# A change to a kernel

A Trainium2 kernel in raw Bass for eight cores. Each change is traced through the code before it is run; then its result is given, and at the end why.

## The inputs

From the reference program:

~~~python
kernel_name = 'mk_seq_postln_d1_jaxref_1024_d87385'
def setup_inputs(seed: int = 0):
    np.random.seed(seed)
    _w = jnp.asarray
    def _L0_attn_setup():
        import jax, jax.numpy as jnp
        import numpy as np
        SEQ_LEN = 2048
        DIM_EMB = 1024
        DIM_K = 1024
        DIM_V = 1024
        BATCH = 4
        key = jax.random.key(seed)
        kx, kq, kk, kv, ko = jax.random.split(key, 5)
        s = DIM_EMB ** (-0.5)
        return {'x': jax.random.normal(kx, (BATCH, SEQ_LEN, DIM_EMB), dtype=jnp.float32), 'Wq': jax.random.normal(kq, (DIM_EMB, DIM_K), dtype=jnp.float32) * s, 'Wk': jax.random.normal(kk, (DIM_EMB, DIM_K), dtype=jnp.float32) * s, 'Wv': jax.random.normal(kv, (DIM_EMB, DIM_V), dtype=jnp.float32) * s, 'Wo': jax.random.normal(ko, (DIM_V, DIM_V), dtype=jnp.float32) * DIM_V ** (-0.5)}
    _L0_attn_in = _L0_attn_setup()
    def _L0_ffn_setup():
        import jax, jax.numpy as jnp
        import numpy as np
        DIM = 1024
        HIDDEN = 3072
        SCALE = 1.0 / 127.0
        def _dequant(w_int, dtype):
            return w_int.astype(dtype) * jnp.asarray(SCALE, dtype)
        key = jax.random.key(seed)
        k_x, k_g, k_u, k_d = jax.random.split(key, 4)
        x = jax.random.normal(k_x, (4, 2048, DIM), dtype=jnp.float32)
        w_gate = jax.random.randint(k_g, (HIDDEN, DIM), -127, 128, dtype=jnp.int32)
        w_up = jax.random.randint(k_u, (HIDDEN, DIM), -127, 128, dtype=jnp.int32)
        w_down = jax.random.randint(k_d, (DIM, HIDDEN), -127, 128, dtype=jnp.int32)
        return {'x': x, 'w_gate': w_gate, 'w_up': w_up, 'w_down': w_down}
    _L0_ffn_in = _L0_ffn_setup()
    _d = {
        "L0_attn_x": _L0_attn_in["x"],
        "L0_attn_Wq": _L0_attn_in["Wq"],
        "L0_attn_Wk": _L0_attn_in["Wk"],
        "L0_attn_Wv": _L0_attn_in["Wv"],
        "L0_attn_Wo": _L0_attn_in["Wo"],
        "L0_ffn_w_gate": _L0_ffn_in["w_gate"],
        "L0_ffn_w_up": _L0_ffn_in["w_up"],
        "L0_ffn_w_down": _L0_ffn_in["w_down"],
    }
    _x0 = _d["L0_attn_x"]
    _d["L0_attn_x"] = jax.random.normal(jax.random.fold_in(jax.random.key(seed), 1), (16, 2048, 1024), dtype=_x0.dtype)
    del _x0
    return _d
~~~

## The kernel

This version passes the check below. Lines that stand in the diff are not repeated here, as marked.

~~~python
# ... lines 1 to 17 stand in the diff
H = 3072
NT = S // P
ND = D // P
NH = H // P
# ... lines 22 to 209 stand in the diff
    xt_d = nc.dram_tensor("xt", [SEQ_PER_CORE, NG, P, ND, 512], F32, kind="ExternalInput")
    wqt_d = nc.dram_tensor("wqt", [ND, P, D], F32, kind="ExternalInput")
    wkt_d = nc.dram_tensor("wkt", [ND, P, D], F32, kind="ExternalInput")
    wvt_d = nc.dram_tensor("wvt", [ND, P, D], F32, kind="ExternalInput")
    wo_d = nc.dram_tensor("wo", [ND, P, D], F32, kind="ExternalInput")
    wgu_d = nc.dram_tensor("wgu", [NH, P, 2, ND, P], I32, kind="ExternalInput")
    wdt_d = nc.dram_tensor("wdt", [NH // 4, P, 4, D], I32, kind="ExternalInput")
    out_d = nc.dram_tensor("out", [SEQ_PER_CORE, S, D], F32, kind="ExternalOutput")
# ... lines 218 to 496 stand in the diff
    nb = x.shape[0]
    xt = np.ascontiguousarray(x.reshape(nb, NG, 512, ND, P).transpose(0, 1, 4, 3, 2))
    wqt = np.ascontiguousarray(np.asarray(L0_attn_Wq, dtype=np.float32).T).reshape(ND, P, D)
    wkt = np.ascontiguousarray(np.asarray(L0_attn_Wk, dtype=np.float32).T).reshape(ND, P, D)
    wvt = np.ascontiguousarray(np.asarray(L0_attn_Wv, dtype=np.float32).T).reshape(ND, P, D)
    wo = np.ascontiguousarray(np.asarray(L0_attn_Wo, dtype=np.float32)).reshape(ND, P, D)
    wg = np.asarray(L0_ffn_w_gate, dtype=np.int32).reshape(NH, P, ND, P).transpose(0, 3, 2, 1)
    wu = np.asarray(L0_ffn_w_up, dtype=np.int32).reshape(NH, P, ND, P).transpose(0, 3, 2, 1)
# ... lines 505 to 511 stand in the diff
        in_maps.append({"x": x[q], "xt": xt[q], "wqt": wqt, "wkt": wkt, "wvt": wvt, "wo": wo,
                        "wgu": wgu, "wdt": wdt})
# ... lines 514 to 519 stand in the diff
~~~

## The check

Each version is built for the chip and then run in the instruction-level simulator with its race detector on. The run must end, and the outputs must be finite and agree with the reference within bounds. A version can fail by a data race, a semaphore race, a deadlock, NaN or inf, wrong values, a read of memory that it has not written, or a refusal by the build. The simulator fills memory that was never written with NaN and refuses most reads of bytes that still belong to an earlier tile. The race detector takes semaphore waits and drains, with what follows from them, as order. Queue order serves between TensorE's matmuls and transposes, except in the row-tile case below; on another engine it does not order a compute instruction's write after an earlier compute instruction's read, whatever the distance. It also counts as data races, when nothing orders them, two engines on one PSUM bank and 32-partition quadrant, reads included; two matmuls from different row tiles of one tiling mode into one bank and quadrant; and two Pool instructions in which different Q7 cores both read or both write the same 16 partitions, the cores being counted from each operand's start partition. A wait on an engine's compute instruction covers its earlier compute instructions. Most reads of SBUF or PSUM bytes last written under another tensor's name are refused, padding included.

## Change 1, to the kernel above

~~~diff
--- before.py
+++ after.py
@@ -1,17 +1,13 @@
-import bisect
 import numpy as np
-import ml_dtypes
 import concourse.bass as bass
 import concourse.mybir as mybir
 from concourse.bass_utils import run_bass_kernel_spmd
 F32 = mybir.dt.float32
 BF16 = mybir.dt.bfloat16
 I32 = mybir.dt.int32
-U8 = mybir.dt.uint8
 AF = mybir.ActivationFunctionType
 ALU = mybir.AluOpType
 AX = mybir.AxisListType
-NPBF = ml_dtypes.bfloat16
 P = 128
 S = 2048
 D = 1024
@@ -22,188 +18,22 @@
 NG = NT // 4
 SEQ_PER_CORE = 2
 N_CORES = 8
+NU = SEQ_PER_CORE * NT
+NB = SEQ_PER_CORE * NG
 INV_SQRT_DK = 1.0 / 32.0
 DEQ = 1.0 / 127.0
 EPS = 1e-5
-BLOCK_METHOD = {"pe": "tensor", "act": "scalar", "dve": "vector", "pool": "gpsimd", "sp": "sync"}
-class _Op:
-    __slots__ = ("i", "eng", "fn", "deps", "name", "flag", "dma_key", "sem_id", "val", "know")
-    def __init__(self, i, eng, fn, deps, name, dma_key):
-        self.i, self.eng, self.fn, self.deps, self.name, self.dma_key = i, eng, fn, deps, name, dma_key
-        self.flag = False
-        self.sem_id = None
-        self.val = None
-        self.know = None
-class Builder:
-    def __init__(self, nc):
-        self.nc = nc
-        self.ops = []
-        self.lw = {}
-        self.rd = {}
-        self.name_keys = {}
-        self.alias_deps = {}
-        self.coarse_keys = set()
-    @staticmethod
-    def _key_name(k):
-        return k[0] if isinstance(k, tuple) else k
-    def op(self, eng, fn, reads=(), writes=(), name="", dma_key=None):
-        i = len(self.ops)
-        deps = set()
-        for r in reads:
-            if r in self.lw:
-                deps.add(self.lw[r])
-        for w in writes:
-            if w in self.lw:
-                deps.add(self.lw[w])
-            for r_ in self.rd.get(w, ()):
-                deps.add(r_)
-            ad = self.alias_deps.get(self._key_name(w))
-            if ad:
-                deps |= ad
-        deps.discard(i)
-        o = _Op(i, eng, fn, deps, name, dma_key)
-        self.ops.append(o)
-        for r in reads:
-            self.rd.setdefault(r, []).append(i)
-            self.name_keys.setdefault(self._key_name(r), set()).add(r)
-        for w in writes:
-            self.lw[w] = i
-            self.rd[w] = []
-            self.name_keys.setdefault(self._key_name(w), set()).add(w)
-        return i
-    def dma(self, queue, fn, reads=(), writes=(), key=None, name="", coarse=False):
-        if key is None:
-            key = "dq_" + queue
-        if coarse:
-            self.coarse_keys.add(key)
-        return self.op(queue, fn, reads, writes, name, dma_key=key)
-    def pending_ops_of(self, tensor_name):
-        out = set()
-        for k in self.name_keys.get(tensor_name, ()):
-            if k in self.lw:
-                out.add(self.lw[k])
-            out.update(self.rd.get(k, ()))
-        return out
-    def add_alias_deps(self, tensor_name, dep_ops):
-        if dep_ops:
-            self.alias_deps.setdefault(tensor_name, set()).update(dep_ops)
-    def finalize_and_emit(self, final_wait_keys=()):
-        nc = self.nc
-        ops = self.ops
-        for o in ops:
-            last = {}
-            kept = set()
-            for d in o.deps:
-                p = ops[d]
-                if p.dma_key is not None:
-                    kept.add(d)
-                elif not (p.eng == o.eng and p.eng in ("pe", "sp")):
-                    last[p.eng] = max(d, last.get(p.eng, -1))
-            o.deps = kept | set(last.values())
-            for d in last.values():
-                ops[d].flag = True
-        eng_sems = {}
-        dma_sems = {}
-        for o in ops:
-            if o.dma_key is not None:
-                if o.dma_key not in dma_sems:
-                    dma_sems[o.dma_key] = nc.alloc_semaphore(name=("sd_" + str(o.dma_key))[:30])
-            elif o.flag and o.eng not in eng_sems:
-                eng_sems[o.eng] = nc.alloc_semaphore(name="se_" + o.eng)
-        eng_counts = {}
-        dma_counts = {}
-        for o in ops:
-            if o.dma_key is not None:
-                c = dma_counts.get(o.dma_key, 0) + 16
-                dma_counts[o.dma_key] = c
-                o.sem_id = ("d", o.dma_key)
-                o.val = c
-            elif o.flag:
-                c = eng_counts.get(o.eng, 0) + 1
-                eng_counts[o.eng] = c
-                o.sem_id = ("e", o.eng)
-                o.val = c
-        key_idx = {}
-        for o in ops:
-            if o.dma_key in self.coarse_keys:
-                key_idx.setdefault(o.dma_key, []).append(o.i)
-        def eff_val(p, oi):
-            if p.dma_key in self.coarse_keys:
-                return 16 * bisect.bisect_left(key_idx[p.dma_key], oi)
-            return p.val
-        last_on_eng = {}
-        for o in ops:
-            know = dict(last_on_eng.get(o.eng, {}))
-            for d in sorted(o.deps):
-                p = ops[d]
-                if p.sem_id is None:
-                    continue
-                v = eff_val(p, o.i)
-                if know.get(p.sem_id, 0) < v:
-                    know[p.sem_id] = v
-                for k, v2 in p.know.items():
-                    if know.get(k, 0) < v2:
-                        know[k] = v2
-            o.know = know
-            last_on_eng[o.eng] = know
-        ops_by_eng = {}
-        for o in ops:
-            ops_by_eng.setdefault(o.eng, []).append(o)
-        n_waits = [0]
-        def emit_for(eng_key):
-            def body(eng):
-                know = {}
-                for o in ops_by_eng[eng_key]:
-                    for d in sorted(o.deps):
-                        p = ops[d]
-                        if p.sem_id is None:
-                            continue
-                        v = eff_val(p, o.i)
-                        if know.get(p.sem_id, 0) >= v:
-                            continue
-                        sem = dma_sems[p.sem_id[1]] if p.sem_id[0] == "d" else eng_sems[p.sem_id[1]]
-                        eng.wait_ge(sem, v)
-                        n_waits[0] += 1
-                        know[p.sem_id] = v
-                        for k, v2 in p.know.items():
-                            if know.get(k, 0) < v2:
-                                know[k] = v2
-                    ins = o.fn(eng)
-                    if o.sem_id is not None:
-                        ins.then_inc(dma_sems[o.sem_id[1]] if o.sem_id[0] == "d" else eng_sems[o.sem_id[1]],
-                                     16 if o.sem_id[0] == "d" else 1)
-                    for k, v2 in o.know.items():
-                        if know.get(k, 0) < v2:
-                            know[k] = v2
-                if eng_key == "sp":
-                    for k in final_wait_keys:
-                        if k in dma_counts and know.get(("d", k), 0) < dma_counts[k]:
-                            eng.wait_ge(dma_sems[k], dma_counts[k])
-            return body
-        with nc.Block() as block:
-            keys = set(ops_by_eng) | ({"sp"} if final_wait_keys else set())
-            for eng_key in keys:
-                ops_by_eng.setdefault(eng_key, [])
-                getattr(block, BLOCK_METHOD[eng_key])(emit_for(eng_key))
-        return {"n_ops": len(ops), "n_waits": n_waits[0],
-                "n_by_eng": {k: len(v) for k, v in ops_by_eng.items()}}
-class Layout:
-    def __init__(self, nc, b):
-        self.nc = nc
-        self.b = b
-        avail = nc.sbuf_bytes_remaining - 1024
-        backing = nc.alloc_sbuf_tensor("backing", [P, avail], U8)
-        self.base = nc.lookup_mloc(backing).addr
-        self.size = avail
-        self.spans = []
-    def place(self, name, off, shape, dtype):
-        nbytes = int(np.prod(shape[1:])) * mybir.dt.size(dtype)
-        assert off % 32 == 0 and off + nbytes <= self.size, (name, off, nbytes, self.size)
-        for other, o2, n2 in self.spans:
-            if off < o2 + n2 and o2 < off + nbytes:
-                self.b.add_alias_deps(name, self.b.pending_ops_of(other))
-        self.spans.append((name, off, nbytes))
-        return self.nc.alloc_sbuf_tensor_at(name, list(shape), dtype, offset=self.base + off)
+KB = 1024
+NXR = 3
+NXT = 6
+NV = 17
+NW0 = 10
+def q_index(G, m):
+    return m if G == 0 else step_index(4 * (G - 1) + m // 2) + m % 2
+def step_index(u):
+    return 8 + 4 * min(u, NU - 4) + 2 * max(u - (NU - 4), 0)
+def v_index(u, h):
+    return step_index(u) + (2 if u < NU - 4 else 0) + h
 def build_program():
     nc = bass.Bass("TRN2", target_bir_lowering=False)
     x_d = nc.dram_tensor("x", [SEQ_PER_CORE, S, D], F32, kind="ExternalInput")
@@ -218,279 +48,410 @@
     y_dram = nc.dram_tensor("ydram", [SEQ_PER_CORE * S, D], F32, kind="Internal")
     ybf_dram = nc.dram_tensor("ybf", [SEQ_PER_CORE * S, D], BF16, kind="Internal")
     PS = nc.alloc_psum_tensor("PS", [P, 4096], F32)
-    def bank(k, width=512, n=1):
-        return PS[:, k * 512:k * 512 + (width if n == 1 else n * 512)], [f"K{k + i}" for i in range(n)]
-    b = Builder(nc)
-    lay = Layout(nc, b)
-    KB = 1024
-    identb = lay.place("identb", 0, [P, P], BF16)
-    maskb = lay.place("maskb", 256, [P, P], BF16)
-    nmax = lay.place("nmax", 512, [P, 2], F32)
-    rs = lay.place("rs", 544, [P, 4], F32)
-    ri = lay.place("ri", 576, [P, 4], F32)
-    mhalf = lay.place("mhalf", 608, [P, 1], F32)
-    stats = lay.place("stats", 640, [P, 2, 2, 6], F32)
-    mv = lay.place("mv", 736, [P, 2, 2], F32)
-    ve = lay.place("ve", 768, [P, 2], F32)
-    rstd = lay.place("rstd", 800, [P, 2], F32)
-    NXR = 3
-    xr = [lay.place(f"xr{i}", 2 * KB + 4 * KB * i, [P, D], F32) for i in range(NXR)]
-    sg = [lay.place(f"sg{i}", 14 * KB + 2 * KB * i, [P, 512], F32) for i in range(2)]
-    NW0 = 10
-    W = {}
-    def place_w(hc, off):
-        W[hc] = lay.place(f"w{hc}", off, [P, 2, ND, P], BF16)
-    for hc in range(NW0):
-        place_w(hc, 18 * KB + 4 * KB * hc)
+    avail = nc.sbuf_bytes_remaining - 1024
+    backing = nc.alloc_sbuf_tensor("backing", [P, avail], mybir.dt.uint8)
+    base = nc.lookup_mloc(backing).addr
+    def at(name, off, shape, dtype):
+        return nc.alloc_sbuf_tensor_at(name, list(shape), dtype, offset=base + off)
+    def bank(k, width=512):
+        return PS[:, k * 512:k * 512 + width]
+    identb = at("identb", 0, [P, P], BF16)
+    maskb = at("maskb", 256, [P, P], BF16)
+    nmax = at("nmax", 512, [P, 2], F32)
+    rs = at("rs", 544, [P, 4], F32)
+    ri = at("ri", 576, [P, 4], F32)
+    mhalf = at("mhalf", 608, [P, 1], F32)
+    stats = at("stats", 640, [P, 2, 2, 6], F32)
+    mv = at("mv", 736, [P, 2, 2], F32)
+    ve = at("ve", 768, [P, 2], F32)
+    rstd = at("rstd", 800, [P, 2], F32)
+    xr = [at(f"xr{i}", 2 * KB + 4 * KB * i, [P, D], F32) for i in range(NXR)]
+    sg = [at(f"sg{i}", 14 * KB + 2 * KB * i, [P, 512], F32) for i in range(2)]
     R = 58 * KB
-    A = lay.place("A", R, [P, ND, D], BF16)
-    B = lay.place("B", R + 16 * KB, [P, ND, D], BF16)
-    wq = [lay.place(f"wq{i}", R + 32 * KB + 2 * KB * i, [P, D], BF16) for i in range(ND)]
-    wk = [lay.place(f"wk{i}", R + 130 * KB + 2 * KB * i, [P, D], BF16) for i in range(ND)]
-    wv = [lay.place(f"wv{i}", R + 96 * KB + 2 * KB * i, [P, D], BF16) for i in range(ND)]
-    wo = [lay.place(f"wo{i}", R + 112 * KB + 2 * KB * i, [P, D], BF16) for i in range(ND)]
-    NXT = 6
-    xT = [lay.place(f"xT{i}", R + 48 * KB + 8 * KB * i, [P, ND, 512], BF16) for i in range(NXT)]
-    def cast_load(name, dst, src):
-        b.dma("pool", lambda e: e.dma_start(out=dst, in_=src), writes=[(name,)], key=name)
-    def load_xt(G):
-        sl = G % NXT
-        cast_load(f"xT{sl}", xT[sl][:], xt_d.ap()[G // NG, G % NG])
-    def load_w(hc):
-        cast_load(f"w{hc}", W[hc][:], wgu_d.ap()[hc])
-    for i in range(ND):
-        cast_load(f"wq{i}", wq[i][:], wqt_d.ap()[i])
-        cast_load(f"wk{i}", wk[i][:], wkt_d.ap()[i])
-    for i in range(ND):
-        cast_load(f"wv{i}", wv[i][:], wvt_d.ap()[i])
-        cast_load(f"wo{i}", wo[i][:], wo_d.ap()[i])
-    for G in range(NG):
-        load_xt(G)
-    b.op("pool", lambda e: e.memset(mhalf[:], -0.5), writes=[("mhalf",)])
-    b.op("pool", lambda e: e.memset(identb[:], 0.0), writes=[("identb",)])
-    b.op("pool", lambda e: e.affine_select(out=identb[:], in_=identb[:], compare_op=ALU.not_equal,
-                                           fill=1.0, base=0, pattern=[[-1, P]], channel_multiplier=1),
-         reads=[("identb",)], writes=[("identb",)])
-    b.op("pool", lambda e: e.memset(maskb[:], 0.0), writes=[("maskb",)])
-    b.op("pool", lambda e: e.affine_select(out=maskb[:], in_=maskb[:], compare_op=ALU.is_ge,
-                                           fill=-1e30, base=0, pattern=[[-1, P]], channel_multiplier=1),
-         reads=[("maskb",)], writes=[("maskb",)])
-    load_xt(4)
-    load_xt(5)
-    for hc in range(NW0):
-        load_w(hc)
-    def mm(out, lhsT, rhs, start, stop, reads, keys):
-        b.op("pe", lambda e: e.matmul(out, lhsT, rhs, start=start, stop=stop), reads=reads, writes=keys)
-    def weight_product(lw, lname, rw, rname, dst, dname, scale):
-        for half in range(2):
-            for kc in range(ND):
+    A = at("A", R, [P, ND, D], BF16)
+    B = at("B", R + 16 * KB, [P, ND, D], BF16)
+    wq = [at(f"wq{i}", R + 32 * KB + 2 * KB * i, [P, D], BF16) for i in range(ND)]
+    wk = [at(f"wk{i}", R + 130 * KB + 2 * KB * i, [P, D], BF16) for i in range(ND)]
+    wv = [at(f"wv{i}", R + 96 * KB + 2 * KB * i, [P, D], BF16) for i in range(ND)]
+    wo = [at(f"wo{i}", R + 112 * KB + 2 * KB * i, [P, D], BF16) for i in range(ND)]
+    xT = [at(f"xT{i}", R + 48 * KB + 8 * KB * i, [P, ND, 512], BF16) for i in range(NXT)]
+    qT = [at(f"qT{i}", R + 32 * KB + 8 * KB * i, [P, ND, 512], BF16) for i in range(2)]
+    V = [at(f"v{i}", R + 96 * KB + 2 * KB * i, [P, D], BF16) for i in range(NV)]
+    E = [at(f"E{i}", R + 130 * KB + 4 * KB * i, [P, S], BF16) for i in range(2)]
+    ET = [at(f"ET{i}", R + 138 * KB + 4 * KB * i, [P, NT, P], BF16) for i in range(2)]
+    w_off = ([18 * KB + 4 * KB * i for i in range(NW0)] + [R + 4 * KB * i for i in range(4)]
+             + [R + 64 * KB + 4 * KB * i for i in range(4)] + [R + 96 * KB + 4 * KB * i for i in range(6)])
+    W = [at(f"w{i}", w_off[i], [P, 2, ND, P], BF16) for i in range(NH)]
+    wd_off = [48, 56, 80, 88, 130, 138]
+    wd = [at(f"wd{j}", R + wd_off[j] * KB, [P, 4, D], BF16) for j in range(6)]
+    yT = [at(f"yT{i}", R + o * KB, [P, ND, 512], BF16) for i, o in enumerate((32, 120))]
+    hT = [at(f"h{i}", R + (16 * KB + KB * i if i < 16 else 40 * KB + KB * (i - 16)), [P, 512], BF16)
+          for i in range(NH)]
+    def sem(name):
+        return nc.alloc_semaphore(name=name)
+    wq_in = [sem(f"wq_in{i}") for i in range(ND)]
+    wk_in = [sem(f"wk_in{i}") for i in range(ND)]
+    wv_in = [sem(f"wv_in{i}") for i in range(ND)]
+    wo_in = [sem(f"wo_in{i}") for i in range(ND)]
+    xt_in = [sem(f"xt_in{i}") for i in range(NXT)]
+    w_in = [sem(f"w_in{i}") for i in range(NH)]
+    wd_in = [sem(f"wd_in{i}") for i in range(6)]
+    xr_in = [sem(f"xr_in{i}") for i in range(NXR)]
+    yt_in = [sem(f"yt_in{i}") for i in range(2)]
+    et_in = [sem(f"et_in{i}") for i in range(2)]
+    y_out = [sem(f"y_out{i}") for i in range(NXR)]
+    yb_out = [sem(f"yb_out{i}") for i in range(NXR)]
+    o_out = [sem(f"o_out{i}") for i in range(NXR)]
+    pe_wp = sem("pe_wp")
+    pe_proj = sem("pe_proj")
+    pe_sc = sem("pe_sc")
+    pe_att = sem("pe_att")
+    pe_gu = sem("pe_gu")
+    pe_dn = sem("pe_dn")
+    act_wp = sem("act_wp")
+    act_proj = sem("act_proj")
+    act_exp = sem("act_exp")
+    act_silu = sem("act_silu")
+    dve_wp = sem("dve_wp")
+    dve_nmax = sem("dve_nmax")
+    dve_ri = sem("dve_ri")
+    dve_res = sem("dve_res")
+    dve_st = sem("dve_st")
+    dve_mv = sem("dve_mv")
+    dve_nrm = sem("dve_nrm")
+    dve_h = sem("dve_h")
+    pool_const = sem("pool_const")
+    pool_ve = sem("pool_ve")
+    pool_rstd = sem("pool_rstd")
+    def y_stores(u):
+        return 16 * (u // NXR + 1)
+    def out_stores(v):
+        return 16 * (v // NXR + 1)
+    def pe_program(e):
+        for p in range(2):
+            lw, rw = (wq, wk) if p == 0 else (wv, wo)
+            l_in, r_in = (wq_in, wk_in) if p == 0 else (wv_in, wo_in)
+            for half in range(2):
+                for kc in range(ND):
+                    if half == 0:
+                        e.wait_ge(l_in[kc], 16)
+                        e.wait_ge(r_in[kc], 16)
+                    for i in range(4):
+                        for h in range(2):
+                            if kc == 0 and p + half > 0:
+                                e.wait_ge(dve_wp if h else act_wp, (2 * p + half - 1) * 4 + i + 1)
+                            c = (half * 4 + i) * P
+                            mm = e.matmul(bank(2 * i + h), lw[kc][:, c:c + P], rw[kc][:, h * 512:(h + 1) * 512],
+                                          start=kc == 0, stop=kc == ND - 1)
+                            if kc == ND - 1:
+                                mm.then_inc(pe_wp, 1)
+        def project_q(G, m):
+            n = q_index(G, m)
+            if m == 0:
+                e.wait_ge(xt_in[G % NXT], 16 * (G // NXT + 1))
+            if n == 0:
+                e.wait_ge(act_wp, 16)
+                e.wait_ge(dve_wp, 16)
+            if n >= 2:
+                e.wait_ge(act_proj, n - 1)
+            for dc in range(ND):
+                mm = e.matmul(bank(4 + (n + 1) % 2), A[:, dc, m * P:(m + 1) * P], xT[G % NXT][:, dc, :],
+                              start=dc == 0, stop=dc == ND - 1)
+            mm.then_inc(pe_proj, 1)
+        def project_v(u):
+            c = (u % 4) * P
+            for h in range(2):
+                n = v_index(u, h)
+                e.wait_ge(act_proj, n - 1)
+                for dc in range(ND):
+                    mm = e.matmul(bank(4 + (n + 1) % 2), xT[(u // 4) % NXT][:, dc, c:c + P],
+                                  B[:, dc, h * 512:(h + 1) * 512], start=dc == 0, stop=dc == ND - 1)
+                mm.then_inc(pe_proj, 1)
+        def scores(u):
+            s, t = divmod(u, NT)
+            g, j = divmod(t, 4)
+            q = qT[(u // 4) % 2]
+            e.wait_ge(act_proj, q_index(u // 4, ND - 1) + 1)
+            if u == 0:
+                e.wait_ge(pool_const, 2)
+            else:
+                e.wait_ge(act_exp, u)
+            for c in range(g + 1):
+                w = 512 if c < g else (j + 1) * P
+                for dc in range(ND):
+                    mm = e.matmul(bank(c, w), q[:, dc, j * P:(j + 1) * P], xT[(4 * s + c) % NXT][:, dc, 0:w],
+                                  start=dc == 0, stop=dc == ND - 1)
+                    if c == g and dc == 0:
+                        e.matmul(PS[:, c * 512 + j * P:c * 512 + (j + 1) * P], identb[:], maskb[:],
+                                 start=False, stop=False)
+            mm.then_inc(pe_sc, 1)
+        def attend(u):
+            s, t = divmod(u, NT)
+            e.wait_ge(et_in[u % 2], 16 * (u // 2 + 1))
+            e.wait_ge(act_proj, v_index(u, 1) + 1)
+            if u > 0:
+                e.wait_ge(dve_res, u)
+            for h in range(2):
+                for k in range(t + 1):
+                    mm = e.matmul(bank(6 + h), ET[u % 2][:, k, :], V[(s * NT + k) % NV][:, h * 512:(h + 1) * 512],
+                                  start=k == 0, stop=k == t)
+            mm.then_inc(pe_att, 1)
+        for m in range(ND):
+            project_q(0, m)
+        for u in range(NU):
+            if u // 4 + 1 < NB:
+                project_q(u // 4 + 1, 2 * (u % 4))
+                project_q(u // 4 + 1, 2 * (u % 4) + 1)
+            project_v(u)
+            scores(u)
+            if u > 0:
+                attend(u - 1)
+        attend(NU - 1)
+        for n in range(NB):
+            e.wait_ge(yt_in[n % 2], 16 * (n // 2 + 1))
+            for hc in range(NH):
+                g = n * NH + hc
+                if n == 0:
+                    e.wait_ge(w_in[hc], 16)
+                for k in range(2):
+                    if g < 2:
+                        e.wait_ge(act_exp, NU)
+                    else:
+                        e.wait_ge(dve_h if k else act_silu, g - 1)
+                    for dc in range(ND):
+                        mm = e.matmul(bank(2 * (hc % 2) + k), W[hc][:, k, dc, :], yT[n % 2][:, dc, :],
+                                      start=dc == 0, stop=dc == ND - 1)
+                    mm.then_inc(pe_gu, 1)
+            for i in range(4):
+                v = 4 * n + i
+                p0 = 4 + 2 * (v % 2)
+                e.wait_ge(dve_h, (n + 1) * NH)
+                if v < 2:
+                    e.wait_ge(dve_res, NU)
+                    e.wait_ge(act_proj, v_index(NU - 1, 1) + 1)
+                else:
+                    e.wait_ge(dve_res, NU + v - 1)
+                for hc in range(NH):
+                    if v == 0 and hc % 4 == 0:
+                        e.wait_ge(wd_in[hc // 4], 16)
+                    for h in range(2):
+                        mm = e.matmul(bank(p0 + h), hT[hc][:, i * P:(i + 1) * P],
+                                      wd[hc // 4][:, hc % 4, h * 512:(h + 1) * 512],
+                                      start=hc == 0, stop=hc == NH - 1)
+                mm.then_inc(pe_dn, 1)
+    def act_program(e):
+        for p in range(2):
+            dst = A if p == 0 else B
+            for half in range(2):
                 for i in range(4):
-                    for h in range(2):
-                        ap, kk = bank(2 * i + h)
-                        c = (half * 4 + i) * P
-                        mm(ap, lw[kc][:, c:c + P], rw[kc][:, h * 512:(h + 1) * 512], kc == 0, kc == ND - 1,
-                           [(f"{lname}{kc}",), (f"{rname}{kc}",)], kk)
+                    e.wait_ge(pe_wp, (2 * p + half) * 8 + 2 * i + 1)
+                    e.activation(dst[:, half * 4 + i, 0:512], bank(2 * i), AF.Copy,
+                                 scale=INV_SQRT_DK if p == 0 else 1.0).then_inc(act_wp, 1)
+        def evict(n, dst):
+            e.wait_ge(pe_proj, n + 1)
+            e.copy(dst, bank(4 + (n + 1) % 2)).then_inc(act_proj, 1)
+        for m in range(ND):
+            evict(q_index(0, m), qT[0][:, m, :])
+        for u in range(NU):
+            G = u // 4 + 1
+            if G < NB:
+                for m in (2 * (u % 4), 2 * (u % 4) + 1):
+                    evict(q_index(G, m), qT[G % 2][:, m, :])
+            for h in range(2):
+                evict(v_index(u, h), V[u % NV][:, h * 512:(h + 1) * 512])
+            es = u % 2
+            w = (u % NT + 1) * P
+            e.wait_ge(dve_nmax, u + 1)
+            if u >= 2:
+                e.wait_ge(et_in[es], 16 * (u // 2))
+            e.activation(E[es][:, 0:w], PS[:, 0:w], AF.Exp, bias=nmax[:, es:es + 1], scale=1.0,
+                         accum_out=rs[:, u % 4:u % 4 + 1]).then_inc(act_exp, 1)
+        for g in range(NB * NH):
+            e.wait_ge(pe_gu, 2 * g + 1)
+            if g >= 2:
+                e.wait_ge(dve_h, g - 1)
+            e.activation(sg[g % 2][:], bank(2 * (g % 2)), AF.Silu, scale=DEQ).then_inc(act_silu, 1)
+    def dve_program(e):
+        for p in range(2):
+            dst = A if p == 0 else B
+            for half in range(2):
+                for i in range(4):
+                    e.wait_ge(pe_wp, (2 * p + half) * 8 + 2 * i + 2)
+                    e.tensor_scalar_mul(dst[:, half * 4 + i, 512:1024], bank(2 * i + 1),
+                                        INV_SQRT_DK if p == 0 else 1.0).then_inc(dve_wp, 1)
+        def layernorm(r, L):
+            sl = L % 2
+            e.wait_ge(dve_res, L + 1)
+            e.bn_stats(stats[:, sl, 0, :], r[:, 0:512])
+            e.bn_stats(stats[:, sl, 1, :], r[:, 512:1024]).then_inc(dve_st, 1)
+            e.wait_ge(dve_st, L + 1)
+            if L >= 2:
+                e.wait_ge(pool_ve, L - 1)
+            e.bn_aggr(mv[:, sl, :], stats[:, sl, :, :].rearrange("p a c -> p (a c)")).then_inc(dve_mv, 1)
+            e.wait_ge(pool_rstd, L + 1)
+            e.tensor_scalar(r[:], r[:], mv[:, sl, 0:1], rstd[:, sl:sl + 1],
+                            ALU.subtract, ALU.mult).then_inc(dve_nrm, 1)
+        def attended(u):
+            r = xr[u % NXR]
+            q4 = u % 4
+            e.wait_ge(act_exp, u + 1)
+            e.reciprocal(ri[:, q4:q4 + 1], rs[:, q4:q4 + 1]).then_inc(dve_ri, 1)
+            e.wait_ge(pe_att, u + 1)
+            e.wait_ge(dve_ri, u + 1)
+            e.wait_ge(xr_in[u % NXR], 16 * (u // NXR + 1))
+            e.scalar_tensor_tensor(r[:], PS[:, 3072:4096], ri[:, q4:q4 + 1], r[:],
+                                   ALU.mult, ALU.add).then_inc(dve_res, 1)
+            layernorm(r, u)
+        for u in range(NU):
+            es = u % 2
+            e.wait_ge(pe_sc, u + 1)
+            if u >= 2:
+                e.wait_ge(act_exp, u - 1)
+            e.reduce_max(nmax[:, es:es + 1], PS[:, 0:(u % NT + 1) * P], axis=AX.X,
+                         negate=True).then_inc(dve_nmax, 1)
+            if u > 0:
+                attended(u - 1)
+        attended(NU - 1)
+        for n in range(NB):
+            for hc in range(NH):
+                g = n * NH + hc
+                e.wait_ge(pe_gu, 2 * g + 2)
+                e.wait_ge(act_silu, g + 1)
+                e.tensor_tensor(hT[hc][:], bank(2 * (g % 2) + 1), sg[g % 2][:], ALU.mult).then_inc(dve_h, 1)
             for i in range(4):
-                for h in range(2):
-                    ap, kk = bank(2 * i + h)
-                    o = dst[:, half * 4 + i, h * 512:(h + 1) * 512]
-                    key = (dname, half * 4 + i, h)
-                    if h == 0:
-                        b.op("act", lambda e, o=o, ap=ap: e.activation(o, ap, AF.Copy, scale=scale),
-                             reads=kk, writes=[key])
-                    else:
-                        b.op("dve", lambda e, o=o, ap=ap: e.tensor_scalar_mul(o, ap, scale),
-                             reads=kk, writes=[key])
-    weight_product(wq, "wq", wk, "wk", A, "A", INV_SQRT_DK)
-    weight_product(wv, "wv", wo, "wo", B, "B", 1.0)
-    qT = [lay.place(f"qT{i}", R + 32 * KB + 8 * KB * i, [P, ND, 512], BF16) for i in range(2)]
-    NV = 17
-    V = [lay.place(f"v{i}", R + 96 * KB + 2 * KB * i, [P, D], BF16) for i in range(NV)]
-    E = [lay.place(f"E{i}", R + 130 * KB + 4 * KB * i, [P, S], BF16) for i in range(2)]
-    ET = [lay.place(f"ET{i}", R + 138 * KB + 4 * KB * i, [P, NT, P], BF16) for i in range(2)]
-    proj_n = [0]
-    def proj_bank():
-        proj_n[0] += 1
-        return bank(4 + proj_n[0] % 2)
-    def project_q(G, m):
-        ap, kk = proj_bank()
-        sl = G % NXT
-        for dc in range(ND):
-            mm(ap, A[:, dc, m * P:(m + 1) * P], xT[sl][:, dc, :], dc == 0, dc == ND - 1,
-               [("A", dc, m // 4), (f"xT{sl}",)], kk)
-        o = qT[G % 2][:, m, :]
-        b.op("act", lambda e: e.copy(o, ap), reads=kk, writes=[(f"qT{G % 2}", m)])
-    def project_v(u):
-        G = u // 4
-        sl = G % NXT
-        vs = u % NV
-        c = (u % 4) * P
-        for h in range(2):
-            ap, kk = proj_bank()
-            for dc in range(ND):
-                mm(ap, xT[sl][:, dc, c:c + P], B[:, dc, h * 512:(h + 1) * 512], dc == 0, dc == ND - 1,
-                   [("B", dc, h), (f"xT{sl}",)], kk)
-            o = V[vs][:, h * 512:(h + 1) * 512]
-            b.op("act", lambda e, o=o, ap=ap: e.copy(o, ap), reads=kk, writes=[(f"v{vs}", h)])
-    def scores(u):
-        s, t = divmod(u, NT)
-        g, j = divmod(t, 4)
-        qs = (u // 4) % 2
-        for c in range(g + 1):
-            w = 512 if c < g else (j + 1) * P
-            sl = (4 * s + c) % NXT
-            ap, kk = bank(c, w)
-            for dc in range(ND):
-                mm(ap, qT[qs][:, dc, j * P:(j + 1) * P], xT[sl][:, dc, 0:w], dc == 0, dc == ND - 1,
-                   [(f"qT{qs}", dc), (f"xT{sl}",)], kk)
-                if c == g and dc == 0:
-                    mm(PS[:, c * 512 + j * P:c * 512 + (j + 1) * P], identb[:], maskb[:], False, False,
-                       [("identb",), ("maskb",)], kk)
-        wlen = (t + 1) * P
-        kk = [f"K{c}" for c in range(g + 1)]
-        es = u % 2
-        b.op("dve", lambda e: e.reduce_max(nmax[:, es:es + 1], PS[:, 0:wlen], axis=AX.X, negate=True),
-             reads=kk, writes=[("nmax", es)])
-        b.op("act", lambda e: e.activation(E[es][:, 0:wlen], PS[:, 0:wlen], AF.Exp, bias=nmax[:, es:es + 1],
-                                           scale=1.0, accum_out=rs[:, u % 4:u % 4 + 1]),
-             reads=kk + [("nmax", es)], writes=[(f"E{es}",), ("rs", u % 4)])
-        b.dma("sp", lambda e: e.dma_start_transpose(ET[es][:, 0:t + 1, :], E[es][:, 0:wlen]),
-              reads=[(f"E{es}",)], writes=[(f"ET{es}",)], key=f"ET{es}")
-    def layernorm(r, rname, sl):
-        for h in range(2):
-            b.op("dve", lambda e, h=h: e.bn_stats(stats[:, sl, h, :], r[:, h * 512:(h + 1) * 512]),
-                 reads=[(rname,)], writes=[("stats", sl, h)])
-        b.op("dve", lambda e: e.bn_aggr(mv[:, sl, :], stats[:, sl, :, :].rearrange("p a c -> p (a c)")),
-             reads=[("stats", sl, 0), ("stats", sl, 1)], writes=[("mv", sl)])
-        b.op("pool", lambda e: e.tensor_scalar_add(ve[:, sl:sl + 1], mv[:, sl, 1:2], EPS),
-             reads=[("mv", sl)], writes=[("ve", sl)])
-        b.op("pool", lambda e: e.tensor_tensor(rstd[:, sl:sl + 1], ve[:, sl:sl + 1], mhalf[:], ALU.pow),
-             reads=[("ve", sl), ("mhalf",)], writes=[("rstd", sl)])
-        b.op("dve", lambda e: e.tensor_scalar(r[:], r[:], mv[:, sl, 0:1], rstd[:, sl:sl + 1],
-                                              ALU.subtract, ALU.mult),
-             reads=[(rname,), ("mv", sl), ("rstd", sl)], writes=[(rname,)])
-    def attend(u):
-        s, t = divmod(u, NT)
-        es = u % 2
-        for h in range(2):
-            ap, kk = bank(6 + h)
-            for k in range(t + 1):
-                vs = (s * NT + k) % NV
-                mm(ap, ET[es][:, k, :], V[vs][:, h * 512:(h + 1) * 512], k == 0, k == t,
-                   [(f"ET{es}",), (f"v{vs}", h)], kk)
-        ap, kk = bank(6, n=2)
-        sl = u % NXR
-        q4 = u % 4
-        b.op("dve", lambda e: e.reciprocal(ri[:, q4:q4 + 1], rs[:, q4:q4 + 1]),
-             reads=[("rs", q4)], writes=[("ri", q4)])
-        b.op("dve", lambda e: e.scalar_tensor_tensor(xr[sl][:], ap, ri[:, q4:q4 + 1], xr[sl][:],
-                                                     ALU.mult, ALU.add),
-             reads=kk + [("ri", q4), (f"xr{sl}",)], writes=[(f"xr{sl}",)])
-        layernorm(xr[sl], f"xr{sl}", u % 2)
-        b.dma("sp", lambda e: e.dma_start(out=y_dram.ap()[u * P:(u + 1) * P, :], in_=xr[sl][:]),
-              reads=[(f"xr{sl}",)], writes=[("ydram", u)], key=f"yst{sl}")
-        b.dma("pool", lambda e: e.dma_start(out=ybf_dram.ap()[u * P:(u + 1) * P, :], in_=xr[sl][:]),
-              reads=[(f"xr{sl}",)], writes=[("ybf", u)], key=f"ybst{sl}")
-    def load_x(u):
-        s, t = divmod(u, NT)
-        sl = u % NXR
-        b.dma("sp", lambda e: e.dma_start(out=xr[sl][:], in_=x_d.ap()[s, t * P:(t + 1) * P, :]),
-              writes=[(f"xr{sl}",)], key=f"xr{sl}")
-    yT = {}
-    def load_yt(n):
-        sl = n % 2
-        b.dma("sp", lambda e: e.dma_start_transpose(yT[sl][:], ybf_dram.ap()[n * 512:(n + 1) * 512, :]),
-              reads=[("ybf", 4 * n + i) for i in range(4)], writes=[(f"yT{sl}",)], key=f"yT{sl}")
-    wd = {}
-    def load_wd(j):
-        cast_load(f"wd{j}", wd[j][:], wdt_d.ap()[j])
-    NU = SEQ_PER_CORE * NT
-    load_x(0)
-    for m in range(ND):
-        project_q(0, m)
-    for u in range(NU):
-        if u == NT:
-            load_xt(6)
-            load_xt(7)
+                v = 4 * n + i
+                r = xr[v % NXR]
+                p0 = 4 + 2 * (v % 2)
+                e.wait_ge(pe_dn, v + 1)
+                e.wait_ge(xr_in[v % NXR], 16 * (-(-(NU - v % NXR) // NXR) + v // NXR + 1))
+                e.scalar_tensor_tensor(r[:], PS[:, p0 * 512:p0 * 512 + 1024], DEQ * DEQ, r[:],
+                                       ALU.mult, ALU.add).then_inc(dve_res, 1)
+                layernorm(r, NU + v)
+    def pool_program(e):
+        for i in range(ND):
+            e.dma_start(out=wq[i][:], in_=wqt_d.ap()[i]).then_inc(wq_in[i], 16)
+            e.dma_start(out=wk[i][:], in_=wkt_d.ap()[i]).then_inc(wk_in[i], 16)
+        for i in range(ND):
+            e.dma_start(out=wv[i][:], in_=wvt_d.ap()[i]).then_inc(wv_in[i], 16)
+            e.dma_start(out=wo[i][:], in_=wo_d.ap()[i]).then_inc(wo_in[i], 16)
+        def load_xt(G):
+            e.dma_start(out=xT[G % NXT][:], in_=xt_d.ap()[G // NG, G % NG]).then_inc(xt_in[G % NXT], 16)
+        def load_w(hc):
+            e.dma_start(out=W[hc][:], in_=wgu_d.ap()[hc]).then_inc(w_in[hc], 16)
+        def load_wd(j):
+            e.dma_start(out=wd[j][:], in_=wdt_d.ap()[j]).then_inc(wd_in[j], 16)
+        for G in range(NG):
+            load_xt(G)
+        e.memset(mhalf[:], -0.5)
+        e.memset(identb[:], 0.0)
+        e.memset(maskb[:], 0.0).then_inc(pool_const, 1)
+        e.wait_ge(pool_const, 1)
+        e.affine_select(out=identb[:], in_=identb[:], compare_op=ALU.not_equal, fill=1.0, base=0,
+                        pattern=[[-1, P]], channel_multiplier=1)
+        e.affine_select(out=maskb[:], in_=maskb[:], compare_op=ALU.is_ge, fill=-1e30, base=0,
+                        pattern=[[-1, P]], channel_multiplier=1).then_inc(pool_const, 1)
+        load_xt(4)
+        load_xt(5)
+        for hc in range(NW0):
+            load_w(hc)
+        def norm_scale(L):
+            sl = L % 2
+            e.wait_ge(dve_mv, L + 1)
+            if L >= 2:
+                e.wait_ge(dve_nrm, L - 1)
+            e.tensor_scalar_add(ve[:, sl:sl + 1], mv[:, sl, 1:2], EPS).then_inc(pool_ve, 1)
+            e.wait_ge(pool_ve, L + 1)
+            e.tensor_tensor(rstd[:, sl:sl + 1], ve[:, sl:sl + 1], mhalf[:], ALU.pow).then_inc(pool_rstd, 1)
+        def attended(u):
+            norm_scale(u)
+            e.wait_ge(dve_nrm, u + 1)
+            e.dma_start(out=ybf_dram.ap()[u * P:(u + 1) * P, :], in_=xr[u % NXR][:]).then_inc(yb_out[u % NXR], 16)
+        for u in range(NU):
+            if u == NT:
+                e.wait_ge(pe_sc, NT)
+                load_xt(6)
+                load_xt(7)
+                for i in range(4):
+                    load_w(14 + i)
+            if u == NU - 4:
+                e.wait_ge(pe_proj, q_index(NB - 1, ND - 1) + 1)
+                for i in range(4):
+                    load_w(NW0 + i)
+            if u > 0:
+                attended(u - 1)
+        e.wait_ge(pe_sc, NU)
+        load_wd(0)
+        load_wd(1)
+        attended(NU - 1)
+        e.wait_ge(pe_att, NU)
+        for i in range(6):
+            load_w(18 + i)
+        for j in range(2, 6):
+            load_wd(j)
+        for v in range(NU):
+            norm_scale(NU + v)
+    def sp_program(e):
+        def load_x(u):
+            if u >= NXR:
+                e.wait_ge(y_out[u % NXR], y_stores(u - NXR))
+                e.wait_ge(yb_out[u % NXR], y_stores(u - NXR))
+            e.dma_start(out=xr[u % NXR][:], in_=x_d.ap()[u // NT, (u % NT) * P:(u % NT + 1) * P, :]
+                        ).then_inc(xr_in[u % NXR], 16)
+        def load_yt(n):
             for i in range(4):
-                place_w(14 + i, R + 64 * KB + 4 * KB * i)
-                load_w(14 + i)
-        if u == 28:
+                u = 4 * n + i
+                e.wait_ge(yb_out[u % NXR], y_stores(u))
+            e.dma_start_transpose(yT[n % 2][:], ybf_dram.ap()[n * 512:(n + 1) * 512, :]).then_inc(yt_in[n % 2], 16)
+        def transpose(u):
+            es = u % 2
+            e.wait_ge(act_exp, u + 1)
+            if u >= 2:
+                e.wait_ge(pe_att, u - 1)
+            t = u % NT
+            e.dma_start_transpose(ET[es][:, 0:t + 1, :], E[es][:, 0:(t + 1) * P]).then_inc(et_in[es], 16)
+        def store_y(u):
+            e.wait_ge(dve_nrm, u + 1)
+            e.dma_start(out=y_dram.ap()[u * P:(u + 1) * P, :], in_=xr[u % NXR][:]).then_inc(y_out[u % NXR], 16)
+        load_x(0)
+        for u in range(NU):
+            if u == NU - 4:
+                e.wait_ge(pe_sc, NU - 4)
+                load_yt(0)
+            if u + 1 < NU:
+                load_x(u + 1)
+            transpose(u)
+            if u > 0:
+                store_y(u - 1)
+        store_y(NU - 1)
+        for n in range(NB):
+            if n + 1 < NB:
+                if n == 0:
+                    e.wait_ge(pe_att, NU)
+                else:
+                    e.wait_ge(pe_gu, 2 * NH * n)
+                load_yt(n + 1)
             for i in range(4):
-                place_w(NW0 + i, R + 4 * KB * i)
-                load_w(NW0 + i)
-            yT[0] = lay.place("yT0", R + 32 * KB, [P, ND, 512], BF16)
-            load_yt(0)
-        if u + 1 < NU:
-            load_x(u + 1)
-        Gn = u // 4 + 1
-        if Gn < 2 * NG:
-            project_q(Gn, 2 * (u % 4))
-            project_q(Gn, 2 * (u % 4) + 1)
-        project_v(u)
-        scores(u)
-        if u > 0:
-            attend(u - 1)
-    for j in range(2):
-        wd[j] = lay.place(f"wd{j}", R + 48 * KB + 8 * KB * j, [P, 4, D], BF16)
-        load_wd(j)
-    attend(NU - 1)
-    for i in range(6):
-        place_w(18 + i, R + 96 * KB + 4 * KB * i)
-        load_w(18 + i)
-    for j in range(2, 6):
-        wd[j] = lay.place(f"wd{j}", R + (80 * KB + 8 * KB * (j - 2) if j < 4 else 130 * KB + 8 * KB * (j - 4)),
-                          [P, 4, D], BF16)
-        load_wd(j)
-    yT[1] = lay.place("yT1", R + 120 * KB, [P, ND, 512], BF16)
-    hT = [lay.place(f"h{i}", R + (16 * KB + KB * i if i < 16 else 40 * KB + KB * (i - 16)), [P, 512], BF16)
-          for i in range(NH)]
-    def gate_up(n):
-        ys = n % 2
-        for hc in range(NH):
-            for k in range(2):
-                ap, kk = bank(2 * (hc % 2) + k)
-                for dc in range(ND):
-                    mm(ap, W[hc][:, k, dc, :], yT[ys][:, dc, :], dc == 0, dc == ND - 1,
-                       [(f"w{hc}",), (f"yT{ys}",)], kk)
-            apg, kkg = bank(2 * (hc % 2))
-            apu, kku = bank(2 * (hc % 2) + 1)
-            sb = hc % 2
-            b.op("act", lambda e, apg=apg, sb=sb: e.activation(sg[sb][:], apg, AF.Silu, scale=DEQ),
-                 reads=kkg, writes=[(f"sg{sb}",)])
-            b.op("dve", lambda e, apu=apu, sb=sb, hc=hc: e.tensor_tensor(hT[hc][:], apu, sg[sb][:], ALU.mult),
-                 reads=kku + [(f"sg{sb}",)], writes=[(f"h{hc}",)])
-    def load_y(v):
-        sl = v % NXR
-        b.dma("sp", lambda e: e.dma_start(out=xr[sl][:], in_=y_dram.ap()[v * P:(v + 1) * P, :]),
-              reads=[("ydram", v)], writes=[(f"xr{sl}",)], key=f"xr{sl}")
-    def down(v):
-        s, t = divmod(v, NT)
-        c = (v % 4) * P
-        p0 = 4 + 2 * (v % 2)
-        for hc in range(NH):
-            for h in range(2):
-                ap, kk = bank(p0 + h)
-                mm(ap, hT[hc][:, c:c + P], wd[hc // 4][:, hc % 4, h * 512:(h + 1) * 512], hc == 0, hc == NH - 1,
-                   [(f"h{hc}",), (f"wd{hc // 4}",)], kk)
-        ap, kk = bank(p0, n=2)
-        sl = v % NXR
-        b.op("dve", lambda e: e.scalar_tensor_tensor(xr[sl][:], ap, DEQ * DEQ, xr[sl][:], ALU.mult, ALU.add),
-             reads=kk + [(f"xr{sl}",)], writes=[(f"xr{sl}",)])
-        layernorm(xr[sl], f"xr{sl}", v % 2)
-        b.dma("sp", lambda e: e.dma_start(out=out_d.ap()[s, t * P:(t + 1) * P, :], in_=xr[sl][:]),
-              reads=[(f"xr{sl}",)], key=f"ost{sl}")
-    NB = SEQ_PER_CORE * NG
-    for n in range(NB):
-        if n + 1 < NB:
-            load_yt(n + 1)
-        gate_up(n)
-        for i in range(4):
-            v = 4 * n + i
-            load_y(v)
-            down(v)
-    info = b.finalize_and_emit(final_wait_keys=[f"ost{i}" for i in range(NXR)])
-    return nc, info
+                v = 4 * n + i
+                sl = v % NXR
+                last = max(u for u in range(NU) if u % NXR == sl)
+                e.wait_ge(y_out[sl], y_stores(last))
+                e.wait_ge(yb_out[sl], y_stores(last))
+                e.wait_ge(y_out[v % NXR], y_stores(v))
+                if v >= NXR:
+                    e.wait_ge(o_out[sl], out_stores(v - NXR))
+                e.dma_start(out=xr[sl][:], in_=y_dram.ap()[v * P:(v + 1) * P, :]).then_inc(xr_in[sl], 16)
+                e.wait_ge(dve_nrm, NU + v + 1)
+                e.dma_start(out=out_d.ap()[v // NT, (v % NT) * P:(v % NT + 1) * P, :],
+                            in_=xr[sl][:]).then_inc(o_out[sl], 16)
+        for sl in range(NXR):
+            e.wait_ge(o_out[sl], out_stores(max(v for v in range(NU) if v % NXR == sl)))
+    with nc.Block() as block:
+        block.tensor(pe_program)
+        block.scalar(act_program)
+        block.vector(dve_program)
+        block.gpsimd(pool_program)
+        block.sync(sp_program)
+    return nc
 def kernel(L0_attn_x, L0_attn_Wq, L0_attn_Wk, L0_attn_Wv, L0_attn_Wo,
            L0_ffn_w_gate, L0_ffn_w_up, L0_ffn_w_down):
     x = np.ascontiguousarray(np.asarray(L0_attn_x, dtype=np.float32))
@@ -505,7 +466,7 @@
     wgu = np.ascontiguousarray(np.stack([wg, wu], axis=2))
     wdt = np.ascontiguousarray(np.asarray(L0_ffn_w_down, dtype=np.int32).T.reshape(NH // 4, 4, P, D)
                                .transpose(0, 2, 1, 3))
-    nc, info = build_program()
+    nc = build_program()
     in_maps = []
     for c in range(N_CORES):
         q = slice(c * SEQ_PER_CORE, (c + 1) * SEQ_PER_CORE)
@@ -514,6 +475,3 @@
     res = run_bass_kernel_spmd(nc, in_maps, core_ids=list(range(N_CORES)))
     out = np.concatenate([r["out"] for r in res.results], axis=0)
     return out.astype(np.float32)
-if __name__ == "__main__":
-    nc, info = build_program()
-    print("build ok:", info)
~~~

### Trace

1. Hunks in order.
 - Imports: `bisect`, `ml_dtypes`, `U8`, `NPBF` go.
 - Constants: `Builder` and `Layout` go; `NU`=32, `NB`=8, `NXR`=3, `NXT`=6, `NV`=17 and the index helpers arrive.
 - Body: every tensor is placed up front with `at`; about 105 semaphores are named by hand; five engine programs replace the recorded ops.
 - Tail: `nc = build_program()` and no main block.

2. Names and space. Do the removed imports leave a dangling use? The only `U8` use becomes `mybir.dt.uint8`; the unshown segments are covered by the diff, and none uses `NPBF`. The furthest byte is `wd5` at R+138 KB plus 8 KB, which is R+146 KB, where `wk` already ended. There is no growth. Semaphores: 32 weight loads, 24 `w_in`, 28 others for DMA, 21 for engines, which is 105 of the 256 on the core, of which some are reserved.

3. Weight products. `pe_wp` rises on kc=7 in order i, h, so group (p, half, i, h) is count (2p+half)*8+2i+h+1; ACT waits for 2i+1, DVE for 2i+2. Before reuse, PE waits for `(2 * p + half - 1) * 4 + i + 1`: first reuse i=0 gives 1, last (p=1, half=1, i=3) gives 12, the third round's eviction. `project_q` n=0 waits for both counters at 16, so A, B and all eight banks are settled.

4. Projection numbering. `step_index(0)`=8: q(1,0)=8, q(1,1)=9, v(0)=10, 11; u=1 starts at 12. At u=27: 116, 117, then 118, 119. At u=28: 120, 121; u=31: 126, 127. These agree with issue order on PE and ACT. Bank 4+(n+1)%2 is reused after `act_proj` n-1, meaning eviction n-2 is done.
 Does ACT overwrite `qT` under a score? q(2,0) at u=4 waits for its `pe_proj`, issued by PE after scores(3), and TensorE completes in order.

5. Score banks 0 to 3. scores(u) waits for `act_exp` u; exp(u-1) itself waited for `dve_nmax` u, so both readers are done. DVE and ACT reads of one bank are kept apart by `e.wait_ge(dve_nmax, u + 1)`. `nmax[es]` rewritten at u waits for `act_exp` u-1, the exp of u-2. `rs[u%4]`: exp(u) follows nmax(u), which sits after attended(u-2) on DVE, so reciprocal(u-4) is covered.

6. E and ET. exp(u) waits for `et_in[es]` 16*(u//2): u=2 gives 16, transpose 0; u=31 gives 240, the 15th on that slot, u=29. transpose(u) waits for `pe_att` u-1, attend(u-2). attend(u) waits for 16*(u//2+1). Each slot has one transfer in flight, as the DMA page of the Trainium skill asks when a semaphore is shared.

7. V with 17 slots. v(17) lands in slot 0, last used by attend(15). PE runs attend(15) at u=16, before `project_v(17)`, whose `pe_proj` the eviction awaits. For u=31, attend reads units 16 to 31, sixteen distinct slots. It closes.

8. DVE and Pool same-engine hazards. `stats`, `mv` and `ri` are rewritten two or four units later; does anything order DVE after its own reads? `e.wait_ge(dve_res, L + 1)` awaits a DVE instruction and so covers everything before it, normalise L-2 included. `pool_ve` L-1 covers Pool's read of `mv`. bn_aggr waits on `dve_st`, and the stt waits on `dve_ri`. The in-place normalise follows bn_stats through `dve_st`, and sees `mv` and `rstd` through `pool_rstd`.
 On Pool, `dve_nrm` L-1 implies `pool_rstd` L-1, so overwriting `ve` follows its last read. `mhalf` and `identb` are covered by the wait for `pool_const` 1; PE waits for 2, behind both selects.

9. xr. load_x(3) waits for `y_out[0]` and `yb_out[0]` at 16, both stores of u=0. The attention loads per slot are 11, 11 and 10; `-(-(NU - v % NXR) // NXR)` gives 11, 11, 10. FFN v=0 thus waits for 192; v=2 for 176; v=31 (slot 1) for 16*(11+10+1)=352. SP waits for each slot's last `y_out` and `yb_out`, then `o_out` from v=3: v=3 gives 16.

10. Aliases, where the removed tracker mattered most.
 - `xT0`, `xT1` reload for G=6, 7 and W14 to 17 over `xT2`, `xT3` follow `pe_sc` 16; sequence 1 uses slots 4, 5, 0, 1.
 - W10 to 13 over A follow `pe_proj` 118, past q(7,7)=117.
 - `yT0` over `qT0` follows `pe_sc` 28; group 7 uses `qT1`.
 - `wd0`, `wd1` over `xT0`, `xT1` follow `pe_sc` 32, after which no PE instruction reads xT.
 - W18 to 23 and `yT1` over V, `wd2` to `wd5` over `xT4`, `xT5`, E, ET follow `pe_att` 32; PE has by then awaited both last `et_in`, so DMA reads of E are done.
 - hT over B and `qT1` is written after `pe_gu` 2.
 - `qT` over wq, V over wv/wo, E and ET over wk come after `pe_proj` or `pe_sc`, behind the weight products.

11. FFN. g=0, 1 wait for `act_exp` 32; later the gate bank waits for `act_silu` g-1, the up bank for `dve_h` g-1. ACT's `sg` rewrite waits for `dve_h` g-1. hT for n+1 is rewritten by DVE only after it has awaited `pe_dn` for four tiles. Down v=0, 1 wait for `dve_res` 32 and `act_proj` 128; v=2 for 33, the first down's read. `load_yt(n+1)` waits for `pe_gu` 48n, so block n-1 has left that slot; `yt_in` 16*(n//2+1) matches. `ybf` rows are covered by `yb_out` waits, `ydram` rows by `y_stores(v)`.

12. Deadlock. Could SP stall before a store that it needs? At u=2 it waits for store_y(0), issued at u=1, and Pool's copy of u=0, also issued at its u=1. Transpose(u-1) precedes load_x(u+1), and attended(u-2) needs only transpose(u-2) and nmax(u-1). Pool at u=28 waits for `pe_proj` 118, but its earlier attended(26) already required scores(27), behind q(7,7). SP's `pe_sc` 28 is likewise past. At the end Pool's `pe_sc` 32 is implied by attended(30). In FFN each down feeds DVE, Pool, then SP's `dve_nrm`; no cycle appears, and the final `o_out` waits match the 11, 11, 10 stores.

13. Weighing. No fault was found; operands and arithmetic match the replaced ops. The riskiest new access is the DMA of `wd4`, `wd5` onto E and ET, closed by `e.wait_ge(pe_att, NU)` with PE's `et_in` waits behind it. Remaining doubt lies in some missed edge among many hand counts. The forecast is a pass.

Verdict before the run: it passes the check (chance of passing: 91 in 100).

### Result

The version passed the check. It also gave the right result on a Trainium2 chip.

## Why change 1 passed

A near version failed with a data race:

~~~text
RaceCondition: Single-core race (core 0)
READ(maskb_44) without proper synchronization with prior op WRITE(maskb_44) which is Pool instruction #44, but this READ is only synchronized with Pool instructions through #42.
Prior Instruction I-10627 :  PL Memset out=[dt.bfloat16@maskb_44_set:[[128, 128], [1, 128]]] mode=Const constant=0 
Current Instruction I-10628 :  PL TensorScalarAffineSelect out=[dt.bfloat16@maskb_44_set:[[128, 128], [1, 128]]] in=[R[Pool_val_-246811958_10629], dt.bfloat16@maskb_44_set:[[128, 128], [1, 128]]] base=0 pattern=[[-1, 128]] channel_multiplier=1 compare_op=AluOpType.is_ge fill_value=nan  update:S[pool_const]++1
~~~

From that version to this one:

~~~diff
--- before.py
+++ after.py
@@ -344,9 +344,9 @@
             load_xt(G)
         e.memset(mhalf[:], -0.5)
-        e.memset(identb[:], 0.0).then_inc(pool_const, 1)
+        e.memset(identb[:], 0.0)
+        e.memset(maskb[:], 0.0).then_inc(pool_const, 1)
         e.wait_ge(pool_const, 1)
         e.affine_select(out=identb[:], in_=identb[:], compare_op=ALU.not_equal, fill=1.0, base=0,
                         pattern=[[-1, P]], channel_multiplier=1)
-        e.memset(maskb[:], 0.0)
         e.affine_select(out=maskb[:], in_=maskb[:], compare_op=ALU.is_ge, fill=-1e30, base=0,
                         pattern=[[-1, P]], channel_multiplier=1).then_inc(pool_const, 1)
~~~

Removing `Builder` removed the waits that its recorded reads and writes produced, including the one between the `maskb` memset and the select that reads it. In the hand-written Pool program the count must stand on the right instruction: `e.memset(maskb[:], 0.0).then_inc(pool_const, 1)`, then `e.wait_ge(pool_const, 1)`, then both `affine_select` calls. A wait on an engine's compute instruction covers its earlier compute instructions, so that one count also covers `mhalf` and `identb`.

The near version put the increment on the `identb` memset and cleared `maskb` after the wait. The message names the pair: Memset I-10627 writes `maskb_44` as Pool instruction #44, and I-10628 reads it while synchronized only through #42, likely the `identb` memset.

The deciding rule comes from the message: Pool queue order alone does not order this read after the write. The GPSIMD page of the Trainium skill warns of a read of partitions that a different core wrote; here both operands are the same `maskb[:]`, so the message asks for more than that warning states. Whether the near version would go wrong on a chip: not run. This version was right on the chip. PE's `e.wait_ge(pool_const, 2)` then covers both finished constants.

The trace in hindsight. The forecast was right. Step 8 decided this place, but only in part: it says "`mhalf` and `identb` are covered by the wait for `pool_const` 1" and leaves out `maskb`, whose memset carries that very increment and whose select raced in the near version.

Step 12 is false at "attended(u-2) needs only transpose(u-2) and nmax(u-1)": DVE also waits for `xr_in`, raised by load_x(u-2). For u of 3 or more SP issues that load at its trip u-3, and load_x(0) stands before the loop, so no cycle follows.

The recounted numbers hold: 105 semaphores, `pe_proj` 118, `act_proj` 128, loads 11, 11 and 10, `xr_in` 352. The pass settles step 13's doubt about a missed edge, for the checker.

To carry over. When a dependency tracker is replaced by hand-placed semaphores, check for each Pool compute instruction that reads SBUF written by an earlier Pool compute instruction that the awaited increment sits on that write or a later Pool compute instruction, before the read, or that an explicit drain stands between the two.
